# A change to a kernel

A Trainium2 kernel in Tile. Each change is traced through the code before it is run; then its result is given, and at the end why.

## The inputs

The reference program's inputs, by name, type and shape:

~~~text
L0_attn_a_x: float32 [2, 2048, 256]
L0_attn_a_gamma: float32 [256]
L0_attn_a_w_qkva: float32 [768, 256]
L0_attn_b_W_q: float32 [256, 1024]
L0_attn_b_W_k: float32 [256, 1024]
L0_attn_b_W_v: float32 [256, 1024]
L0_attn_b_W_o: float32 [1024, 256]
L0_ffn_W1: float32 [1024, 256]
L0_ffn_b1: float32 [1024]
L0_ffn_W2: float32 [256, 1024]
L0_ffn_b2: float32 [256]
~~~

## The kernel

This version passes the check below.

~~~python
from contextlib import ExitStack
import concourse.bass as bass
import concourse.tile as tile
from concourse import mybir
from concourse.masks import make_identity, make_upper_triangular
from concourse._compat import with_exitstack
FP = mybir.dt.float32
AF = mybir.ActivationFunctionType
ALU = mybir.AluOpType
AX = mybir.AxisListType
P = 128
B, T, D = 2, 2048, 256
ND = D // P
FF = 4 * D
NF = FF // P
H, DK = 16, 64
NPR = H * DK // P
NCH = B * T // P
CPB = T // P
BC = 4
BT = BC * P
NBLK = T // BT
HC = 2
HT = HC * P
LN_EPS = 1e-5
RMS_EPS = 1e-12
@with_exitstack
def kernel_body(
    ctx: ExitStack,
    tc: tile.TileContext,
    x: bass.AP,
    gamma: bass.AP,
    wqkva_t: bass.AP,
    w_q: bass.AP,
    w_k: bass.AP,
    w_v: bass.AP,
    w_o: bass.AP,
    w1_t: bass.AP,
    b1: bass.AP,
    w2_t: bass.AP,
    b2: bass.AP,
    out: bass.AP,
):
    nc = tc.nc
    xf = x.rearrange("b t d -> (b t) d")
    of = out.rearrange("b t d -> (b t) d")
    const = ctx.enter_context(tc.tile_pool(name="const", bufs=1))
    psum = ctx.enter_context(tc.tile_pool(name="psum", bufs=8, space=bass.MemoryType.PSUM))
    def bank(shape, name):
        return psum.tile(shape, FP, tag="ps", name=name)
    x_sb = const.tile([P, NCH, D], FP, name="x_sb")
    wqkva = const.tile([P, ND, 3 * D], FP, name="wqkva")
    gam = const.tile([P, ND], FP, name="gam")
    b1_sb = const.tile([P, NF], FP, name="b1_sb")
    b2_sb = const.tile([P, D], FP, name="b2_sb")
    w1 = const.tile([P, ND, FF], FP, name="w1")
    w2 = const.tile([P, NF, D], FP, name="w2")
    wq = const.tile([P, ND, H * DK], FP, name="wq")
    wk = const.tile([P, ND, H * DK], FP, name="wk")
    wv = const.tile([P, ND, H * DK], FP, name="wv")
    wo = const.tile([P, NPR, D], FP, name="wo")
    blocks = [b * CPB + k * BC for k in range(NBLK) for b in range(B)]
    def rows(ap, g0, n):
        return ap[g0 * P : (g0 + n) * P, :].rearrange("(c p) d -> p c d", p=P)
    for g0 in blocks:
        nc.sync.dma_start(out=x_sb[:, g0 : g0 + BC, :], in_=rows(xf, g0, BC))
    nc.gpsimd.dma_start(out=wqkva, in_=wqkva_t.rearrange("(c p) e -> p c e", p=P))
    nc.gpsimd.dma_start(out=gam, in_=gamma)
    nc.gpsimd.dma_start(out=w1, in_=w1_t.rearrange("(c p) e -> p c e", p=P))
    nc.gpsimd.dma_start(out=w2, in_=w2_t.rearrange("(c p) e -> p c e", p=P))
    nc.gpsimd.dma_start(out=b1_sb, in_=b1)
    nc.gpsimd.dma_start(out=b2_sb, in_=b2.partition_broadcast(P))
    for w_sb, w_in in ((wq, w_q), (wk, w_k), (wv, w_v), (wo, w_o)):
        nc.gpsimd.dma_start(out=w_sb, in_=w_in.rearrange("(c p) e -> p c e", p=P))
    ident = const.tile([P, P], FP, name="ident")
    make_identity(nc, ident)
    mask = const.tile([P, P], FP, name="mask")
    make_upper_triangular(nc, mask, val=1.0, diag=False)
    nc.gpsimd.affine_select(
        out=mask, in_=mask, compare_op=ALU.not_equal, fill=1.0, base=0,
        pattern=[[-1, P]], channel_multiplier=1,
    )
    ones = const.tile([P, P], FP, name="ones")
    nc.vector.memset(ones, 1.0)
    mhalf = const.tile([P, BC], FP, name="mhalf")
    nc.gpsimd.memset(mhalf, -0.5)
    def normed(pool, g0, n, rms=False):
        st = pool.tile([P, n, 6], FP, tag="st", name=f"st{g0}")
        mv = pool.tile([P, n, 2], FP, tag="mv", name=f"mv{g0}")
        rs = pool.tile([P, n], FP, tag="rs", name=f"rs{g0}")
        for c in range(n):
            nc.vector.bn_stats(st[:, c, :], x_sb[:, g0 + c, :])
            nc.vector.bn_aggr(mv[:, c, :], st[:, c, :])
        var = mv[:, :, 1]
        nc.gpsimd.tensor_scalar_add(rs, var, LN_EPS)
        nc.gpsimd.tensor_tensor(rs, rs, mhalf[:, :n], ALU.pow)
        if rms:
            ss = pool.tile([P, n], FP, tag="ss", name=f"ss{g0}")
            nc.gpsimd.tensor_tensor(ss, var, rs, ALU.mult)
            nc.gpsimd.tensor_tensor(ss, ss, rs, ALU.mult)
            nc.gpsimd.tensor_scalar(ss, ss, float(D), RMS_EPS * RMS_EPS, ALU.mult, ALU.max)
            nc.gpsimd.tensor_tensor(ss, ss, mhalf[:, :n], ALU.pow)
            nc.gpsimd.tensor_scalar_mul(ss, ss, float(D) ** 0.5)
            nc.gpsimd.tensor_tensor(rs, rs, ss, ALU.mult)
        xn = pool.tile([P, n, D], FP, tag="xn", name=f"xn{g0}")
        for c in range(n):
            nc.vector.tensor_scalar(
                xn[:, c, :], x_sb[:, g0 + c, :], mv[:, c, 0:1], rs[:, c : c + 1],
                ALU.subtract, ALU.mult,
            )
        xnT = pool.tile([P, ND, n * P], FP, tag="xnT", name=f"xnT{g0}")
        for d in range(ND):
            pt = bank([P, n * P], f"pt{g0}_{d}")
            for c in range(n):
                nc.tensor.transpose(
                    pt[:, c * P : (c + 1) * P], xn[:, c, d * P : (d + 1) * P], ident
                )
            if rms:
                nc.scalar.activation(xnT[:, d, :], pt, AF.Copy, scale=gam[:, d : d + 1])
            else:
                nc.scalar.copy(xnT[:, d, :], pt)
        return xnT
    def ternary(pool, w, name):
        wf = w.rearrange("p c e -> p (c e)")
        n = wf.shape[1]
        part = pool.tile([P, n // 64], FP, tag="part", name=f"part_{name}")
        nc.vector.tensor_reduce(
            part, wf.rearrange("p (a e) -> p a e", e=64), AX.X, ALU.add, apply_absolute_value=True
        )
        tot = pool.tile([P, 1], FP, tag="tot", name=f"tot_{name}")
        nc.vector.tensor_reduce(tot, part, AX.X, ALU.add)
        pm = bank([P, 1], f"pm_{name}")
        nc.tensor.matmul(pm, lhsT=ones, rhs=tot, start=True, stop=True)
        hs = pool.tile([P, 1], FP, tag="hs", name=f"hs_{name}")
        nc.vector.tensor_scalar(hs, pm, 1.0 / (P * n), 1e-8, ALU.mult, ALU.max)
        nc.vector.tensor_scalar_mul(hs, hs, 0.5)
        nhs = pool.tile([P, 1], FP, tag="nhs", name=f"nhs_{name}")
        nc.vector.tensor_scalar_mul(nhs, hs, -1.0)
        t = pool.tile([P, n], FP, tag="t", name=f"t_{name}")
        nc.vector.tensor_scalar(t, wf, hs, None, ALU.is_gt)
        nc.vector.scalar_tensor_tensor(t, wf, nhs, t, ALU.is_lt, ALU.subtract)
        nc.vector.tensor_tensor(t, wf, t, ALU.add)
        nc.vector.tensor_tensor(wf, wf, t, ALU.subtract)
    def scan_block(pool, g0, last):
        xnT = normed(pool, g0, BC, rms=True)
        for e in range(ND):
            ps = []
            for part in (2, 1, 0):
                pq = bank([P, BT], f"pq{g0}_{e}_{part}")
                col = part * D + e * P
                for d in range(ND):
                    nc.tensor.matmul(
                        pq, lhsT=wqkva[:, d, col : col + P], rhs=xnT[:, d, :],
                        start=(d == 0), stop=(d == ND - 1),
                    )
                ps.append(pq)
            pa, pkv, pq = ps
            a = pool.tile([P, BT], FP, tag="a", name=f"a{g0}_{e}")
            nc.scalar.activation(a, pa, AF.Sigmoid)
            sc = pool.tile([P, BT], FP, tag="sc", bufs=6, name=f"sc{g0}_{e}")
            before = last.get(e)
            nc.vector.tensor_tensor_scan(
                sc, a, pkv, 0.0 if before is None else before[:, BT - 1 : BT], ALU.mult, ALU.add
            )
            last[e] = sc
            y = pool.tile([P, BT], FP, tag="y", name=f"y{g0}_{e}")
            nc.vector.tensor_tensor(y, sc, pq, ALU.mult)
            py = bank([P, BC, P], f"py{g0}_{e}")
            for c in range(BC):
                nc.tensor.transpose(py[:, c, :], y[:, c * P : (c + 1) * P], ident)
            xs = x_sb[:, g0 : g0 + BC, e * P : (e + 1) * P]
            nc.vector.tensor_tensor(xs, xs, py, ALU.add)
    def ffn_block(pool, g0, store):
        xnT = normed(pool, g0, BC)
        hT = pool.tile([P, NF, BT], FP, tag="hT", name=f"hT{g0}")
        for f in range(NF):
            ph = bank([P, BT], f"ph{g0}_{f}")
            for d in range(ND):
                nc.tensor.matmul(
                    ph, lhsT=w1[:, d, f * P : (f + 1) * P], rhs=xnT[:, d, :],
                    start=(d == 0), stop=(d == ND - 1),
                )
            nc.scalar.activation(hT[:, f, :], ph, AF.Gelu, bias=b1_sb[:, f : f + 1])
        for c in range(0, BC, 2):
            po = bank([P, 2, D], f"po{g0}_{c}")
            for j in range(2):
                for f in range(NF):
                    nc.tensor.matmul(
                        po[:, j, :], lhsT=hT[:, f, (c + j) * P : (c + j + 1) * P], rhs=w2[:, f, :],
                        start=(f == 0), stop=(f == NF - 1),
                    )
            ob = pool.tile([P, 2, D], FP, tag="ob", name=f"ob{g0}_{c}")
            nc.vector.tensor_tensor(
                ob, po, b2_sb.unsqueeze(1).to_broadcast([P, 2, D]), ALU.add
            )
            xs = x_sb[:, g0 + c : g0 + c + 2, :]
            nc.gpsimd.tensor_tensor(xs, xs, ob, ALU.add)
        if store:
            nc.sync.dma_start(out=rows(of, g0, BC), in_=x_sb[:, g0 : g0 + BC, :])
    def attention(pool, state):
        s_bd, m_bd = [], []
        for b in range(B):
            for lst, nm in ((s_bd, "s"), (m_bd, "m")):
                t = state.tile([P, NPR, P], FP, name=f"{nm}_bd{b}")
                nc.gpsimd.memset(t, 0.0)
                lst.append(t)
        cur = {}
        def project(b, c):
            if c % HC == 0:
                xnT = normed(pool, b * CPB + c, HC)
                qT = pool.tile([P, NPR, HT], FP, tag="qT", bufs=3, name=f"qT{b}_{c}")
                for p0 in range(0, NPR, 2):
                    pq = bank([P, 2, HT], f"hq{b}_{c}_{p0}")
                    for j in range(2):
                        for d in range(ND):
                            nc.tensor.matmul(
                                pq[:, j, :], lhsT=wq[:, d, (p0 + j) * P : (p0 + j + 1) * P],
                                rhs=xnT[:, d, :], start=(d == 0), stop=(d == ND - 1),
                            )
                    nc.scalar.copy(qT[:, p0 : p0 + 2, :], pq)
                cur[b] = xnT, qT
            xnT, qT = cur[b]
            o = (c % HC) * P
            kN = pool.tile([P, H * DK], FP, tag="kN", name=f"kN{b}_{c}")
            vN = pool.tile([P, H * DK], FP, tag="vN", name=f"vN{b}_{c}")
            for w, t, nm in ((wk, kN, "k"), (wv, vN, "v")):
                for h in range(2):
                    pk = bank([P, 512], f"h{nm}{b}_{c}_{h}")
                    for d in range(ND):
                        nc.tensor.matmul(
                            pk, lhsT=xnT[:, d, o : o + P], rhs=w[:, d, h * 512 : (h + 1) * 512],
                            start=(d == 0), stop=(d == ND - 1),
                        )
                    nc.scalar.copy(t[:, h * 512 : (h + 1) * 512], pk)
            return qT[:, :, o : o + P], kN, vN
        def transposed(kN, b, c):
            kT = pool.tile([P, NPR, P], FP, tag="kT", name=f"kT{b}_{c}")
            for g in range(2):
                pk = bank([P, 4, P], f"hkT{b}_{c}_{g}")
                for j in range(4):
                    p = 4 * g + j
                    nc.tensor.transpose(pk[:, j, :], kN[:, p * P : (p + 1) * P], ident)
                nc.vector.tensor_copy(kT[:, 4 * g : 4 * g + 4, :], pk)
            return kT
        mask4 = mask.unsqueeze(1).to_broadcast([P, 4, P])
        def products(lT, g, qT, tag, name):
            pm = pool.tile([P, 2, 4, P], FP, tag=tag, name=name)
            banks = [bank([P, 4, P], f"{name}_{h}") for h in range(2)]
            for j in range(4):
                for half in range(2):
                    for h in range(2):
                        r = slice(h * DK, (h + 1) * DK)
                        o = slice(half * DK, (half + 1) * DK)
                        nc.tensor.matmul(
                            banks[h][o, j, :], lhsT=lT[r, j, o], rhs=qT[r, 4 * g + j, :],
                            start=True, stop=True,
                        )
            for h in range(2):
                nc.vector.tensor_tensor(pm[:, h], banks[h], mask4, ALU.mult)
            return pm
        def apply(pm, g, nat, bd, qT, first, tag, name):
            po = bank([P, 4, P], name + "p")
            for j in range(4):
                p = 4 * g + j
                if not first:
                    nc.tensor.matmul(
                        po[:, j, :], lhsT=bd[:, p, :], rhs=qT[:, p, :], start=True, stop=False
                    )
                for h in range(2):
                    nc.tensor.matmul(
                        po[h * DK : (h + 1) * DK, j, :],
                        lhsT=nat[:, p * P + h * DK : p * P + (h + 1) * DK], rhs=pm[:, h, j, :],
                        start=first, stop=True,
                    )
            res = pool.tile([P, 4, P], FP, tag=tag, bufs=4, name=name)
            nc.scalar.copy(res, po)
            return res
        def update(bd, left, right, name):
            pd = bank([P, NPR, DK], name)
            for p in range(NPR):
                for h in range(2):
                    cols = slice(p * P + h * DK, p * P + (h + 1) * DK)
                    nc.tensor.matmul(
                        pd[h * DK : (h + 1) * DK, p, :], lhsT=left[:, cols], rhs=right[:, cols],
                        start=True, stop=True,
                    )
            for h in range(2):
                r = slice(h * DK, (h + 1) * DK)
                nc.vector.tensor_tensor(bd[r, :, r], bd[r, :, r], pd[r], ALU.add)
        steps = [(b, c) for c in range(CPB) for b in range(B)]
        now = project(*steps[0])
        kT = transposed(now[1], *steps[0])
        for i, (b, c) in enumerate(steps):
            qT, kN, vN = now
            first, final = c == 0, c == CPB - 1
            ahead = steps[i + 1] if i + 1 < len(steps) else None
            nm = f"{b}_{c}"
            p1 = [products(kT[:, 4 * g : 4 * g + 4, :], g, qT, "p1", f"p1_{nm}_{g}") for g in range(2)]
            uT = [apply(p1[g], g, kN, s_bd[b], qT, first, "uT", f"uT{nm}_{g}") for g in range(2)]
            if not final:
                update(s_bd[b], kN, kN, f"ds{nm}")
            if ahead:
                now = project(*ahead)
            p2 = [products(uT[g], g, qT, "p2", f"p2_{nm}_{g}") for g in range(2)]
            if not final:
                uN = pool.tile([P, H * DK], FP, tag="uN", name=f"uN{nm}")
                for g in range(2):
                    pu = bank([P, 4, P], f"hu{nm}_{g}")
                    for j in range(4):
                        nc.tensor.transpose(pu[:, j, :], uT[g][:, j, :], ident)
                    nc.vector.tensor_copy(
                        uN[:, g * 512 : (g + 1) * 512], pu.rearrange("p a e -> p (a e)")
                    )
            if ahead:
                kT = transposed(now[1], *ahead)
            oT = [apply(p2[g], g, vN, m_bd[b], qT, first, "oT", f"oT{nm}_{g}") for g in range(2)]
            if not final:
                update(m_bd[b], uN, vN, f"dm{nm}")
            py = bank([P, D], f"hy{nm}")
            for p in range(NPR):
                nc.tensor.matmul(
                    py, lhsT=oT[p // 4][:, p % 4, :], rhs=wo[:, p, :],
                    start=(p == 0), stop=(p == NPR - 1),
                )
            xs = x_sb[:, b * CPB + c, :]
            nc.vector.tensor_tensor(xs, xs, py, ALU.add)
    with tc.tile_pool(name="scan", bufs=2) as scan_pool, tc.tile_pool(name="ffn1", bufs=2) as ffn_pool:
        last = [{} for _ in range(B)]
        with tc.tile_pool(name="tern", bufs=2) as tern_pool:
            for i, g0 in enumerate(blocks):
                scan_block(scan_pool, g0, last[g0 // CPB])
                if i == 0:
                    ternary(tern_pool, w1, "w1")
                if i == 1:
                    ternary(tern_pool, w2, "w2")
        for g0 in blocks:
            ffn_block(ffn_pool, g0, store=False)
    with tc.tile_pool(name="attn", bufs=2) as attn_pool, tc.tile_pool(name="state", bufs=1) as state_pool:
        attention(attn_pool, state_pool)
    with tc.tile_pool(name="ffn2", bufs=2) as ffn_pool:
        for g0 in blocks:
            ffn_block(ffn_pool, g0, store=True)
def kernel(**inputs):
    import numpy as _np
    import concourse.bacc as _bacc
    import concourse.tile as _tile
    from concourse import mybir as _mybir
    from concourse.bass_utils import run_bass_kernel_spmd as _run
    def given(name):
        return _np.asarray(inputs[name])
    laid_out = {
        "x": given("L0_attn_a_x"),
        "gamma": given("L0_attn_a_gamma").reshape(ND, P).T,
        "wqkva_t": given("L0_attn_a_w_qkva").T,
        "w_q": given("L0_attn_b_W_q"),
        "w_k": given("L0_attn_b_W_k"),
        "w_v": given("L0_attn_b_W_v"),
        "w_o": given("L0_attn_b_W_o"),
        "w1_t": given("L0_ffn_W1").T,
        "b1": given("L0_ffn_b1").reshape(NF, P).T,
        "w2_t": given("L0_ffn_W2").T,
        "b2": given("L0_ffn_b2"),
    }
    nc = _bacc.Bacc("TRN2", target_bir_lowering=False, num_devices=1)
    arrays, args = {}, []
    for name, a in laid_out.items():
        a = _np.ascontiguousarray(a)
        arrays[f"in_{name}_dram"] = a
        args.append(nc.dram_tensor(f"in_{name}_dram", a.shape, _mybir.dt.from_np(a.dtype), kind="ExternalInput").ap())
    out = nc.dram_tensor("out_0_dram", (B, T, D), _mybir.dt.float32, kind="ExternalOutput").ap()
    with _tile.TileContext(nc) as tc:
        kernel_body(tc, *args, out)
    r = _run(nc, [arrays], core_ids=[0])
    return r.results[0]["out_0_dram"]
~~~

## The check

Each version is built for the chip and then run in the instruction-level simulator with its race detector on. The run must end, and the outputs must be finite and agree with the reference within bounds. A version can fail by a data race, a semaphore race, a deadlock, NaN or inf, wrong values, a read of memory that it has not written, or a refusal by the build. The simulator fills memory that was never written with NaN and refuses most reads of bytes that still belong to an earlier tile. Tile gives a tile its slot at its first write; tiles of one tag take their slots in the order in which the code first writes them, while other ready work may be reordered; a deadlock over slots is found when the kernel is built.

## Change 1, to the kernel above

~~~diff
--- before.py
+++ after.py
@@ -20,6 +20,7 @@
 BC = 4
 BT = BC * P
 NBLK = T // BT
+CH = 64
 HC = 2
 HT = HC * P
 LN_EPS = 1e-5
@@ -80,6 +81,10 @@
         out=mask, in_=mask, compare_op=ALU.not_equal, fill=1.0, base=0,
         pattern=[[-1, P]], channel_multiplier=1,
     )
+    mask2 = const.tile([P, CH], FP, name="mask2")
+    for c in range(2):
+        r = slice(c * CH, (c + 1) * CH)
+        nc.gpsimd.tensor_copy(mask2[r, :], mask[r, r])
     ones = const.tile([P, P], FP, name="ones")
     nc.vector.memset(ones, 1.0)
     mhalf = const.tile([P, BC], FP, name="mhalf")
@@ -198,132 +203,180 @@
         if store:
             nc.sync.dma_start(out=rows(of, g0, BC), in_=x_sb[:, g0 : g0 + BC, :])
     def attention(pool, state):
-        s_bd, m_bd = [], []
-        for b in range(B):
-            for lst, nm in ((s_bd, "s"), (m_bd, "m")):
-                t = state.tile([P, NPR, P], FP, name=f"{nm}_bd{b}")
-                nc.gpsimd.memset(t, 0.0)
-                lst.append(t)
+        halves = [slice(0, CH), slice(CH, P)]
+        def feats(h, p):
+            return slice(p * P + h * DK, p * P + (h + 1) * DK)
+        steps = [(b, n) for n in range(CPB) for b in range(B)]
+        d = [dict() for _ in steps]
+        before = {}
         cur = {}
-        def project(b, c):
-            if c % HC == 0:
-                xnT = normed(pool, b * CPB + c, HC)
-                qT = pool.tile([P, NPR, HT], FP, tag="qT", bufs=3, name=f"qT{b}_{c}")
+        def norm(s):
+            b, n = steps[s]
+            if n % HC == 0:
+                cur[b] = normed(pool, b * CPB + n, HC)
+            d[s]["xnT"] = cur[b]
+            d[s]["o"] = (n % HC) * P
+        def project_q(s):
+            b, n = steps[s]
+            if n % HC == 0:
+                xnT = d[s]["xnT"]
+                qT = pool.tile([P, NPR, HT], FP, tag="qT", bufs=2, name=f"qT{b}_{n}")
                 for p0 in range(0, NPR, 2):
-                    pq = bank([P, 2, HT], f"hq{b}_{c}_{p0}")
+                    pq = bank([P, 2, HT], f"hq{b}_{n}_{p0}")
                     for j in range(2):
-                        for d in range(ND):
+                        for e in range(ND):
                             nc.tensor.matmul(
-                                pq[:, j, :], lhsT=wq[:, d, (p0 + j) * P : (p0 + j + 1) * P],
-                                rhs=xnT[:, d, :], start=(d == 0), stop=(d == ND - 1),
+                                pq[:, j, :], lhsT=wq[:, e, (p0 + j) * P : (p0 + j + 1) * P],
+                                rhs=xnT[:, e, :], start=(e == 0), stop=(e == ND - 1),
                             )
                     nc.scalar.copy(qT[:, p0 : p0 + 2, :], pq)
-                cur[b] = xnT, qT
-            xnT, qT = cur[b]
-            o = (c % HC) * P
-            kN = pool.tile([P, H * DK], FP, tag="kN", name=f"kN{b}_{c}")
-            vN = pool.tile([P, H * DK], FP, tag="vN", name=f"vN{b}_{c}")
-            for w, t, nm in ((wk, kN, "k"), (wv, vN, "v")):
-                for h in range(2):
-                    pk = bank([P, 512], f"h{nm}{b}_{c}_{h}")
-                    for d in range(ND):
+                cur[b, "q"] = qT
+            o = d[s]["o"]
+            d[s]["qT"] = cur[b, "q"][:, :, o : o + P]
+        def project(s, w, nm):
+            b, n = steps[s]
+            o = d[s]["o"]
+            t = pool.tile([P, H * DK], FP, tag=nm, name=f"{nm}{b}_{n}")
+            for h in range(2):
+                pk = bank([P, 512], f"h{nm}{b}_{n}_{h}")
+                for e in range(ND):
+                    nc.tensor.matmul(
+                        pk, lhsT=d[s]["xnT"][:, e, o : o + P], rhs=w[:, e, h * 512 : (h + 1) * 512],
+                        start=(e == 0), stop=(e == ND - 1),
+                    )
+                nc.scalar.copy(t[:, h * 512 : (h + 1) * 512], pk)
+            d[s][nm] = t
+        def turned(src, s, nm):
+            b, n = steps[s]
+            t = pool.tile([P, NPR, P], FP, tag=nm, name=f"{nm}{b}_{n}")
+            for g in range(2):
+                pt = bank([P, 4, P], f"h{nm}{b}_{n}_{g}")
+                for j in range(4):
+                    nc.tensor.transpose(pt[:, j, :], src(4 * g + j), ident)
+                nc.vector.tensor_copy(t[:, 4 * g : 4 * g + 4, :], pt)
+            d[s][nm] = t
+        mask8 = mask2.unsqueeze(1).to_broadcast([P, NPR, CH])
+        def products(s, left, nm):
+            b, n = steps[s]
+            banks = [bank([P, NPR, CH], f"h{nm}{b}_{n}_{h}") for h in range(2)]
+            for p in range(NPR):
+                for c in range(2):
+                    for h in range(2):
                         nc.tensor.matmul(
-                            pk, lhsT=xnT[:, d, o : o + P], rhs=w[:, d, h * 512 : (h + 1) * 512],
-                            start=(d == 0), stop=(d == ND - 1),
+                            banks[h][halves[c], p, :], lhsT=d[s][left][halves[h], p, halves[c]],
+                            rhs=d[s]["qT"][halves[h], p, halves[c]], start=True, stop=True,
                         )
-                    nc.scalar.copy(t[:, h * 512 : (h + 1) * 512], pk)
-            return qT[:, :, o : o + P], kN, vN
-        def transposed(kN, b, c):
-            kT = pool.tile([P, NPR, P], FP, tag="kT", name=f"kT{b}_{c}")
-            for g in range(2):
-                pk = bank([P, 4, P], f"hkT{b}_{c}_{g}")
-                for j in range(4):
-                    p = 4 * g + j
-                    nc.tensor.transpose(pk[:, j, :], kN[:, p * P : (p + 1) * P], ident)
-                nc.vector.tensor_copy(kT[:, 4 * g : 4 * g + 4, :], pk)
-            return kT
-        mask4 = mask.unsqueeze(1).to_broadcast([P, 4, P])
-        def products(lT, g, qT, tag, name):
-            pm = pool.tile([P, 2, 4, P], FP, tag=tag, name=name)
-            banks = [bank([P, 4, P], f"{name}_{h}") for h in range(2)]
-            for j in range(4):
-                for half in range(2):
+            d[s][nm] = []
+            for h in range(2):
+                pm = pool.tile([P, NPR, CH], FP, tag=f"{nm}{h}", name=f"{nm}{b}_{n}_{h}")
+                nc.vector.tensor_tensor(pm, banks[h], mask8, ALU.mult)
+                d[s][nm].append(pm)
+        def inter(s, sums, nm):
+            b, n = steps[s]
+            banks = [bank([P, NPR, CH], f"h{nm}{b}_{n}_{c}") for c in range(2)]
+            for c in range(2):
+                if d[s][sums][c] is None:
+                    continue
+                for p in range(NPR):
                     for h in range(2):
-                        r = slice(h * DK, (h + 1) * DK)
-                        o = slice(half * DK, (half + 1) * DK)
                         nc.tensor.matmul(
-                            banks[h][o, j, :], lhsT=lT[r, j, o], rhs=qT[r, 4 * g + j, :],
-                            start=True, stop=True,
+                            banks[c][halves[h], p, :], lhsT=d[s][sums][c][halves[h], p, :],
+                            rhs=d[s]["qT"][halves[h], p, halves[c]],
+                            start=(p == 0), stop=False, skip_group_check=True,
                         )
-            for h in range(2):
-                nc.vector.tensor_tensor(pm[:, h], banks[h], mask4, ALU.mult)
-            return pm
-        def apply(pm, g, nat, bd, qT, first, tag, name):
-            po = bank([P, 4, P], name + "p")
-            for j in range(4):
-                p = 4 * g + j
-                if not first:
-                    nc.tensor.matmul(
-                        po[:, j, :], lhsT=bd[:, p, :], rhs=qT[:, p, :], start=True, stop=False
-                    )
-                for h in range(2):
-                    nc.tensor.matmul(
-                        po[h * DK : (h + 1) * DK, j, :],
-                        lhsT=nat[:, p * P + h * DK : p * P + (h + 1) * DK], rhs=pm[:, h, j, :],
-                        start=first, stop=True,
-                    )
-            res = pool.tile([P, 4, P], FP, tag=tag, bufs=4, name=name)
-            nc.scalar.copy(res, po)
-            return res
-        def update(bd, left, right, name):
-            pd = bank([P, NPR, DK], name)
+            d[s][nm + "b"] = banks
+        def intra(s, sums, nat, pm, nm):
+            b, n = steps[s]
+            banks = d[s][nm + "b"]
             for p in range(NPR):
-                for h in range(2):
-                    cols = slice(p * P + h * DK, p * P + (h + 1) * DK)
-                    nc.tensor.matmul(
-                        pd[h * DK : (h + 1) * DK, p, :], lhsT=left[:, cols], rhs=right[:, cols],
-                        start=True, stop=True,
-                    )
-            for h in range(2):
-                r = slice(h * DK, (h + 1) * DK)
-                nc.vector.tensor_tensor(bd[r, :, r], bd[r, :, r], pd[r], ALU.add)
-        steps = [(b, c) for c in range(CPB) for b in range(B)]
-        now = project(*steps[0])
-        kT = transposed(now[1], *steps[0])
-        for i, (b, c) in enumerate(steps):
-            qT, kN, vN = now
-            first, final = c == 0, c == CPB - 1
-            ahead = steps[i + 1] if i + 1 < len(steps) else None
-            nm = f"{b}_{c}"
-            p1 = [products(kT[:, 4 * g : 4 * g + 4, :], g, qT, "p1", f"p1_{nm}_{g}") for g in range(2)]
-            uT = [apply(p1[g], g, kN, s_bd[b], qT, first, "uT", f"uT{nm}_{g}") for g in range(2)]
-            if not final:
-                update(s_bd[b], kN, kN, f"ds{nm}")
-            if ahead:
-                now = project(*ahead)
-            p2 = [products(uT[g], g, qT, "p2", f"p2_{nm}_{g}") for g in range(2)]
-            if not final:
-                uN = pool.tile([P, H * DK], FP, tag="uN", name=f"uN{nm}")
-                for g in range(2):
-                    pu = bank([P, 4, P], f"hu{nm}_{g}")
-                    for j in range(4):
-                        nc.tensor.transpose(pu[:, j, :], uT[g][:, j, :], ident)
-                    nc.vector.tensor_copy(
-                        uN[:, g * 512 : (g + 1) * 512], pu.rearrange("p a e -> p (a e)")
-                    )
-            if ahead:
-                kT = transposed(now[1], *ahead)
-            oT = [apply(p2[g], g, vN, m_bd[b], qT, first, "oT", f"oT{nm}_{g}") for g in range(2)]
-            if not final:
-                update(m_bd[b], uN, vN, f"dm{nm}")
-            py = bank([P, D], f"hy{nm}")
+                for c in range(2):
+                    for h in range(2):
+                        nc.tensor.matmul(
+                            banks[c][halves[h], p, :], lhsT=d[s][nat][halves[c], feats(h, p)],
+                            rhs=d[s][pm][h][halves[c], p, :],
+                            start=(d[s][sums][c] is None and p == 0), stop=True,
+                            skip_group_check=True,
+                        )
+            t = pool.tile([P, NPR, P], FP, tag=nm, name=f"{nm}{b}_{n}")
+            for c in range(2):
+                nc.scalar.copy(t[:, :, halves[c]], banks[c])
+            d[s][nm] = t
+        def update(s, left, right, sums):
+            b, n = steps[s]
+            prev = before.get((b, sums))
+            last = n == CPB - 1
+            banks = [bank([P, NPR, DK], f"h{sums}{b}_{n}_{c}") for c in range(1 if last else 2)]
+            for p in range(NPR):
+                for c in range(len(banks)):
+                    for h in range(2):
+                        nc.tensor.matmul(
+                            banks[c][halves[h], p, :], lhsT=d[s][left][halves[c], feats(h, p)],
+                            rhs=d[s][right][halves[c], feats(h, p)], start=True, stop=True,
+                        )
+            d[s][sums] = [prev]
+            for c in range(len(banks)):
+                t = state.tile([P, NPR, DK], FP, tag=f"{sums}{b}", bufs=3, name=f"{sums}{b}_{n}_{c}")
+                if prev is None:
+                    nc.vector.tensor_copy(t, banks[c])
+                else:
+                    nc.vector.tensor_tensor(t, prev, banks[c], ALU.add)
+                d[s][sums].append(t)
+                prev = t
+            before[b, sums] = prev
+        def outward(s):
+            b, n = steps[s]
+            py = bank([P, D], f"hy{b}_{n}")
             for p in range(NPR):
                 nc.tensor.matmul(
-                    py, lhsT=oT[p // 4][:, p % 4, :], rhs=wo[:, p, :],
+                    py, lhsT=d[s]["oT"][:, p, :], rhs=wo[:, p, :],
                     start=(p == 0), stop=(p == NPR - 1),
                 )
-            xs = x_sb[:, b * CPB + c, :]
+            xs = x_sb[:, b * CPB + n, :]
             nc.vector.tensor_tensor(xs, xs, py, ALU.add)
+        def keys(s):
+            kN = d[s]["kN"]
+            turned(lambda p: kN[:, p * P : (p + 1) * P], s, "kT")
+        norm(0)
+        norm(1)
+        project(0, wk, "kN")
+        project_q(0)
+        project(0, wv, "vN")
+        keys(0)
+        update(0, "kN", "kN", "S")
+        for s in range(len(steps) + 1):
+            here, past, ahead = s < len(steps), s > 0, s + 1 < len(steps)
+            if past:
+                uN = d[s - 1]["uN"].rearrange("p a e -> p (a e)")
+                d[s - 1]["uN"] = uN
+                update(s - 1, "uN", "vN", "M")
+            if here:
+                products(s, "kT", "p1")
+            if past:
+                products(s - 1, "uT", "p2")
+            if here:
+                inter(s, "S", "uT")
+            if past:
+                inter(s - 1, "M", "oT")
+            if s + 2 < len(steps):
+                norm(s + 2)
+            if ahead:
+                project(s + 1, wk, "kN")
+                project_q(s + 1)
+            if here:
+                intra(s, "S", "kN", "p1", "uT")
+            if past:
+                intra(s - 1, "M", "vN", "p2", "oT")
+            if ahead:
+                update(s + 1, "kN", "kN", "S")
+            if ahead:
+                project(s + 1, wv, "vN")
+                keys(s + 1)
+            if here:
+                uT = d[s]["uT"]
+                turned(lambda p: uT[:, p, :], s, "uN")
+            if past:
+                outward(s - 1)
+                d[s - 1].clear()
     with tc.tile_pool(name="scan", bufs=2) as scan_pool, tc.tile_pool(name="ffn1", bufs=2) as ffn_pool:
         last = [{} for _ in range(B)]
         with tc.tile_pool(name="tern", bufs=2) as tern_pool:
@@ -336,7 +389,8 @@
         for g0 in blocks:
             ffn_block(ffn_pool, g0, store=False)
     with tc.tile_pool(name="attn", bufs=2) as attn_pool, tc.tile_pool(name="state", bufs=1) as state_pool:
-        attention(attn_pool, state_pool)
+        with tc.manual_schedule(engines={mybir.EngineType.PE}):
+            attention(attn_pool, state_pool)
     with tc.tile_pool(name="ffn2", bufs=2) as ffn_pool:
         for g0 in blocks:
             ffn_block(ffn_pool, g0, store=True)
~~~

### Trace

1. Hunks in order.
- `CH = 64` is added.
- `mask2` [128, 64] is added in `const`, filled by two GpSimd copies from `mask[r, r]`.
- `attention` is rewritten. The zeroed `s_bd`/`m_bd` tiles go; `state` tags S0, S1, M0, M1 come with `bufs=3`. `qT` goes from `bufs=3` to `bufs=2`. Tags kN, vN, kT, uN, uT, oT, p10, p11, p20, p21 use the pool's 2 slots. `products`, `inter`, `intra` and `update` use pairs of "ps" banks. The loop is software-pipelined over 32 steps.
- The call is wrapped in `tc.manual_schedule(engines={mybir.EngineType.PE})`.

2. `manual_schedule`. Its body is not printed and the Trainium skill does not say what it does. By its name and argument, TensorE instructions keep the traced order. The slot analysis below is run with that order, and also without it.

3. `qT` lifetimes. `steps = [(b, n) for n in range(CPB) for b in range(B)]` gives s0=(0,0), s1=(1,0), s2=(0,1), s3=(1,1), s4=(0,2), s5=(1,2). A new `qT` is made only when `n % HC == 0`.
- Tile A (qT0_0) is written in the prologue and read for steps 0 and 2.
- Tile B (qT1_0) is written in trip 0 by `project_q(1)` and read for steps 1 and 3.
- Tile C (qT0_2) is written in trip 3 by `project_q(4)` and must take a freed slot.
- Step k reads `qT` in trip k (`products(s, "kT", "p1")`, `inter(s, "S", "uT")`) and in trip k+1 (`products(s - 1, "uT", "p2")`, `inter(s - 1, "M", "oT")`).

Is A free when C is written? A's last reader is `inter(2, "M", "oT")` in trip 3, traced before `project_q(4)`. B's last reader is `inter(3, "M", "oT")` in trip 4, before `project_q(5)` makes D. `intra` reads only `nat` and `pm`, not `qT`. Two slots suffice, exactly; the same holds for trips 27 and 28, which make the last pair.

4. `xnT`, 2 slots. `norm(0)` and `norm(1)` fill both. `norm(2)` and `norm(3)` reuse `cur[b]`. `norm(4)` runs in trip 2 (`s + 2`) and makes a third tile. The first tile's last readers are `project(2, wk)` and `project(2, wv)`, both in trip 1. `norm(5)` runs in trip 3, and the second tile's last reader is `project(3, wv)` in trip 2. Both writes follow their releases. `x_sb` chunks read by `norm` are changed only by their own later `outward`.

5. `kN`: kN(s+1) is written in trip s. It takes the slot of kN(s-1), last read by `intra(s-1, "S")` in trip s-1. Free. `vN`: vN(s+1) is written late in trip s, after `intra(s - 1, "M", "vN", ...)`, the last reader of vN(s-1). Free. `kT`(s-1) dies in trip s-1. `uT`(s) replaces uT(s-2), last read by `products` in trip s-1. `uN`, `oT`, p1 and p2 each die within one trip of their write. No tag holds a third live tile.

6. State tags, 3 slots per (sum, b). `update(0, S)` writes t0, t1. `update(2, S)` runs in trip 1 and writes t2 = t1 + bank, then t3, which needs t0's slot. t0 is `d[0]["S"][1]`, read by `inter(0)` in trip 0. Free. `update(4, S)` in trip 3 writes t4 into t1's slot (read by `inter(2)` in trip 2) and t5 into t2's slot (same reader, and t3's add). For M, `update(2, M)` runs at the start of trip 3, and step 0's `inter` M finished in trip 1. At n=15 one bank is made, and `sums` = [prev, t] still gives `inter` indices 0 and 1.

7. PSUM count in a middle trip. The `inter` banks (2 for uT, 2 for oT) stay open until `intra`. Between them come `pt` (2, in `norm`), `pk` (2) and `pq` (4). Each is drained by a ScalarE copy that waits only on its matmuls and on a slot shown free in steps 3 to 5. Four banks rotate beside the four held. `update` banks drain on VectorE into free state slots. In trip 0, `banks[0]` of `inter` is skipped and first written in `intra`, after later tiles of the tag; it gets its slot then. At most 8 are never all pinned, so no cycle appears. Each `inter` and `update` bank is [128, 8, 64] fp32 = 2048 bytes, one bank.

8. Accumulation flags. The Trainium skill, "PSUM — Partial Sum Buffer", states that a start clears the bits of the whole bank on the quadrants written, and that a matmul without start overwrites where the bit is clear. In `inter`, `start=(p == 0)`: h=0 clears quadrants 0-1, h=1 clears quadrants 2-3. For p=1..7 the columns are disjoint and overwrite. `intra` then adds with start false. For n=0, c=0, `inter` is skipped and `intra` starts at p=0, each h on its own quadrants. For c=1, `d[s][sums][1]` exists and `inter` started the bank. All 128 partitions × 512 columns are written before `nc.scalar.copy`. The values are right.

9. Row tiles. The same page warns that two TensorE writes from different row tiles of one tiling mode into one bank × quadrant collide, and quotes the vendor that different row tiles may not access the same bank at once.
- `products`: the row tile is `halves[h]` and the bank is `banks[h]`. One row tile per bank.
- `update` and `intra`: the row tile is `halves[c]` and the bank is `banks[c]`. One per bank.
- `inter`: `banks[c][halves[h], p, :]` with `lhsT=...[halves[h], p, :]`. Rows 0-63 and rows 64-127 alternate into the same bank, back to back. The quadrants differ (0-1 against 2-3), so the measured bank × quadrant case is not met, but the vendor's whole-bank rule is broken.
- `inter` then `intra` on one bank: `inter` h=1, c=0 writes bank 0 quadrants 2-3 from row tile 64. `intra` c=0, h=1 writes the same bytes from row tile 0. The reverse holds for bank 1, h=0. This is the same bank × quadrant from different row tiles. Both are TensorE instructions; no printed line puts a semaphore between them.

10. Is that pair separated? In middle trips full-array projection matmuls are traced between. In trip 31 `ahead` is false: `inter(30, M)` is followed by `intra(31, S)` on other banks. In trip 32 only `past` holds, so `inter(31, "M", "oT")` is followed directly by `intra(31, "M", ...)`. The last `inter` write is bank 1, h=1, row tile 64, and `inter` h=0 wrote bank 1 quadrants 0-1 from row tile 0 one instruction earlier. `intra` reaches bank 1, quadrants 0-1, from row tile 64 on its third matmul. Nothing but queue order lies between. The pattern exists unsynchronised in every trip, first in trip 0 on the uT bank for c=1.

11. `mask2`. Copy c=0 moves partitions 0-63 to 0-63, c=1 moves 64-127 to 64-127, so each Q7 core reads its own partitions, written by `affine_select`. Both blocks are inclusive triangles, matching `mask8` for local key against local query.

12. Mathematics. Chunks of 64 see S and M of all earlier chunks: c=0 uses `prev`, c=1 uses prev plus chunk 0. `update(s - 1, M)` precedes `inter(s - 1, M)` and reads uN made in the trip before. SBUF use in `attn` shrinks (p1/p2 16 KiB against 32 KiB), while `state` grows from 16 to 24 KiB.

13. Weighing. Slots close in steps 3 to 7, and values close in steps 8 and 12. The open fault is the row-tile mixing of steps 9 and 10: writes from two row tiles into one PSUM bank × quadrant with no ordering beyond the queue. It is present on every schedule. A refusal by the build over `manual_schedule` or the mixed group is possible but rests on unprinted code. The forecast is a PSUM bank conflict reported as a data race, with a pass the next most likely result.

Verdict before the run: it fails with a data race (chance of passing: 42 in 100).

### Result

The version failed with a data race.

~~~text
PsumBankConflict: PSUM bank conflict (core 0): PE WRITE(huT0_0_1_1809) and the earlier PE WRITE(huT0_0_1_1809) both use PSUM bank 2, partitions 0-31, and nothing orders them: the earlier instruction is PE instruction #793 and engine PE is only synchronized with PE instructions through #778. PSUM collision: two Tensor Engine matmuls from different row tiles (stationary operands at SBUF partitions 0 and 64, tiling mode 64x64) write the same PSUM bank quadrant (partitions 0-63 and 0-63) without ordering. The PE array runs different row tiles of one tiling mode concurrently; on trn2 this is NRT error 1004 (PSUM_COLLISION) at 4 or more fp32 columns per matmul and silently wrong sums at 1-2 columns.
Prior Instruction I-1824 :  PE Matmult out=[dt.float32@huT0_0_1_1809_set+448:[[512, 64], [1, 64]]] in=[dt.float32@qT0_0_1685_set+1856:[[2048, 64], [1, 64]], dt.float32@S0_0_0_1766_set+448:[[512, 64], [1, 64]]] start_tensor_calc=False stop_tensor_calc=False tile_size=(64, 64) tile_position=(0, 0) 
Current Instruction I-1862 :  PE Matmult out=[dt.float32@huT0_0_1_1809_set:[[512, 64], [1, 64]]] in=[dt.float32@p10_0_0_1804_set+32768:[[512, 64], [1, 64]], dt.float32@kN0_0_1676_set+65536:[[1024, 64], [1, 64]]] start_tensor_calc=False stop_tensor_calc=True tile_size=(64, 64) tile_position=(64, 0) 
~~~

## Trying a fix

Steps 9 and 10 found this fault: I-1824 is the `inter` matmul from row tile 0, I-1862 the `intra` matmul from row tile 64, both in huT0_0_1, partitions 0-63. The repair must give the two phases separate banks; both `uT` and `oT` use them.

~~~diff
--- before.py
+++ after.py
@@ -274,19 +274,21 @@
         def inter(s, sums, nm):
             b, n = steps[s]
-            banks = [bank([P, NPR, CH], f"h{nm}{b}_{n}_{c}") for c in range(2)]
+            t = pool.tile([P, NPR, P], FP, tag=nm, name=f"{nm}{b}_{n}")
             for c in range(2):
                 if d[s][sums][c] is None:
                     continue
+                pi = bank([P, NPR, CH], f"i{nm}{b}_{n}_{c}")
                 for p in range(NPR):
                     for h in range(2):
                         nc.tensor.matmul(
-                            banks[c][halves[h], p, :], lhsT=d[s][sums][c][halves[h], p, :],
+                            pi[halves[h], p, :], lhsT=d[s][sums][c][halves[h], p, :],
                             rhs=d[s]["qT"][halves[h], p, halves[c]],
-                            start=(p == 0), stop=False, skip_group_check=True,
+                            start=True, stop=True,
                         )
-            d[s][nm + "b"] = banks
+                nc.scalar.copy(t[:, :, halves[c]], pi)
+            d[s][nm] = t
         def intra(s, sums, nat, pm, nm):
             b, n = steps[s]
-            banks = d[s][nm + "b"]
+            banks = [bank([P, NPR, CH], f"h{nm}{b}_{n}_{c}") for c in range(2)]
             for p in range(NPR):
                 for c in range(2):
@@ -295,11 +297,13 @@
                             banks[c][halves[h], p, :], lhsT=d[s][nat][halves[c], feats(h, p)],
                             rhs=d[s][pm][h][halves[c], p, :],
-                            start=(d[s][sums][c] is None and p == 0), stop=True,
-                            skip_group_check=True,
+                            start=True, stop=True,
                         )
-            t = pool.tile([P, NPR, P], FP, tag=nm, name=f"{nm}{b}_{n}")
+            t = d[s][nm]
             for c in range(2):
-                nc.scalar.copy(t[:, :, halves[c]], banks[c])
-            d[s][nm] = t
+                o = t[:, :, halves[c]]
+                if d[s][sums][c] is None:
+                    nc.scalar.copy(o, banks[c])
+                else:
+                    nc.vector.tensor_tensor(o, o, banks[c], ALU.add)
         def update(s, left, right, sums):
             b, n = steps[s]
~~~

Each `intra` bank now has one row tile. Each `inter` bank keeps two row tiles, but on different quadrants, which the run passed over. Slot reuse waits for the drain. `uT` and `oT` are first written in `inter`, after the last readers of the tiles two steps back, and the eight banks are held for less time. The in-place sum reads one PSUM operand. A later fault hidden behind the first remains the main risk. Chance of passing: 85 in 100.

The patched version passed the check.

The run confirms that separate `intra` banks clear the reported conflict; the patched version was not run on a chip. The patch cures the fault. It gives up summing both phases in PSUM: `inter` is copied out and, where earlier sums exist, VectorE adds `intra`. "must give the two phases separate banks" is too strong: a wait by `intra` on TensorE work issued after `inter` would order them too. Inside `inter`, two row tiles still share a bank on different quadrants.

## Why change 1 failed

The deciding rule is in the message and in the Trainium skill, "PSUM — Partial Sum Buffer": TensorE writes from different row tiles of one tiling mode into one bank × quadrant collide, and queue order does not separate them. The original `apply` used full 128-row operands, so no row tiles mixed.

With 64 columns per matmul, an overlap on a chip gives error 1004. In trip 0 the projection matmuls sit between the pair, so overlap is likelier in trip 32, where `intra` follows `inter` directly (not run).

The trace in hindsight. The forecast was right. Steps 9 and 10 decided it. Step 9 names pairs that write the same bytes. The reported pair writes different columns (448-511 against 0-63) and shares only bank and quadrants, which suffices.

Step 12 is right that `state` grows from 16 to 24 KiB: 4 × 4 KiB before, 4 tags × 3 slots × 2 KiB after. It is false in "p1/p2 16 KiB against 32 KiB": before, 2 tags × 2 slots × 4 KiB was 16 KiB, and after, 4 tags × 2 slots × 2 KiB is 16 KiB. The `attn` pool shrinks by 8 KiB only because `qT` goes from 3 slots to 2.

Step 10 is false in "unsynchronised in every trip". In trip 3 eight tiles (2 `pt`, 2 `pk`, 4 `pq`) follow `inter` through the four free banks of step 7, so in traced TensorE order a later one must wait on a ScalarE copy of matmuls issued after `inter`, and that wait covers the pair.

Step 11 is false in "each Q7 core reads its own partitions". The cores are counted from the start partition of the operand, so in the copy for c=1, which starts at partition 64, the first four cores read what the last four wrote in `affine_select`. That copy needs a wait on `affine_select`. The patched version keeps both copies and passed the check.

Step 2 rested on the unprinted `manual_schedule`; the build accepted it. The second concern of step 9, two row tiles alternating into different quadrants inside `inter`, stands in the patched version; the simulator's pass settles nothing about the chip.

To carry over. When matmuls from different row tiles of one tiling mode write one PSUM bank × quadrant, even at different columns, look for a wait, made by the later matmul or by a TensorE instruction between the two, that covers the completion of the earlier one, or for an explicit TensorE drain between the two. Queue order on TensorE alone does not separate them.
